# A change to a kernel

A Trainium2 kernel in raw Bass. Each change is traced through the code before it is run; then its result is given, and at the end why.

## The inputs

The reference program's inputs, by name, type and shape:

~~~text
x: float32 [4, 256, 128]
ctx_1024: float32 [4, 1601, 128]
mask_Bx1xSxS2_ff0: float32 [4, 1, 256, 1601]
L0_xattn_Wq: float32 [128, 128]
L0_xattn_bq: float32 [128]
L0_xattn_Wk: float32 [128, 128]
L0_xattn_bk: float32 [128]
L0_xattn_Wv: float32 [128, 128]
L0_xattn_bv: float32 [128]
L0_xattn_Wo: float32 [128, 128]
L0_xattn_bo: float32 [128]
L0_ffn_Wp: float32 [128, 128]
L0_ffn_sim_matrix: float32 [8, 128]
L0_ffn_temperature: float32 []
L0_ffn_W1: float32 [8, 128, 512]
L0_ffn_b1: float32 [8, 512]
L0_ffn_W2: float32 [8, 512, 128]
L0_ffn_b2: float32 [8, 128]
~~~

## The kernel

This version passes the check below. Parts that the changes do not touch are left out, as marked.

~~~python
from contextlib import ExitStack
import concourse.bass as bass
from concourse import mybir
ALU = mybir.AluOpType
ACT = mybir.ActivationFunctionType
AX_X = mybir.AxisListType.X
F32 = mybir.dt.float32
BF16 = mybir.dt.bfloat16
U32 = mybir.dt.uint32
P = 128
LN_EPS = 1e-5
L2_EPS = 1e-12
MASK_SCALE = -1e9
PARTS = 3
TERMS = [(0, 0), (0, 1), (0, 2), (1, 0), (1, 1), (2, 0)]
LAG = 2
def layer(nc, x, ctx_kv, mask, Wq, bq, Wk, bk, Wv, bv, Wo, bo, Wp, sim, temp, W1, b1, W2, b2, out):
    B, S, D = x.shape
    KV = ctx_kv.shape[1]
    E, _, F = W1.shape
    H = 16
    HD = D // H
    HG = 4
    PAIRS = H // 2
    PR = 2 * HD
    CROW = len(TERMS) * PR
    KROWS = CROW + PARTS
    NCH = -(-KV // P)
    KEYS = [min(P, KV - c * P) for c in range(NCH)]
    SLOTS = HG * NCH
    TT = S // P
    NT = B * TT
    FC = F // P
    EF = E * FC
    GW = D + E
    INV_SQRT_D = float(D) ** -0.5
    BANK = 512
    NK4 = -(-NCH // 4)
    NM2 = -(-NCH // 2)
    MB = 3
    before = [("bias", 0, 0)] + [("ctxT", 0, i) for i in range(NK4)] + [("kT", 0, i) for i in range(NK4)] + \
        [("xnT0", 0, i) for i in range(NT // 4)] + [("q", 0, i) for i in range(B * S // BANK)] + \
        [("shift", 0, 0)] + [("v", 0, i) for i in range(NK4)] + [("maskT", 0, i) for i in range(NM2)] + \
        [("simT", 0, 0), ("WpT", 0, 0), ("WpSim", 0, 0)]
    during = [(1, "v", 0, 2), (3, "v", 0, 3), (4, "oT", -1, 3), (5, "ctxT", 1, 0), (6, "onT", -1, 0),
              (7, "ctxT", 1, 1), (8, "wo", -1, 0), (9, "ctxT", 1, 2), (10, "ctxT", 1, 3), (11, "xnT", -1, 0),
              (12, "kT", 1, 0), (13, "gate", -1, 0), (14, "kT", 1, 1), (15, "kT", 1, 2), (16, "kT", 1, 3),
              (17, "combT", -1, 0), (18, "oT", 0, 0), (19, "b2", -1, 0), (24, "shift", 1, 0), (31, "oT", 0, 1),
              (40, "maskT", 1, 0), (42, "maskT", 1, 1), (43, "oT", 0, 2), (44, "maskT", 1, 2),
              (45, "v", 1, 0), (46, "maskT", 1, 3), (48, "maskT", 1, 4), (49, "v", 1, 1), (50, "maskT", 1, 5),
              (51, "maskT", 1, 6)]
    after = [("oT", B - 1, 3), ("onT", B - 1, 0), ("wo", B - 1, 0), ("xnT", B - 1, 0), ("gate", B - 1, 0),
             ("combT", B - 1, 0), ("b2", B - 1, 0)]
    BY_SCALAR = ("ctxT", "kT", "maskT", "onT")
    HALF = E // 2
    UPS = HALF * FC // 2
    DOWNS = HALF * TT
    BURST = [20, 36]
    DOWN = [21, 37]
    steps = list(before)
    at_slot = {}
    for b in range(B):
        for slot, kind, rel, part in during:
            if 0 <= b + rel < B and (kind, b + rel, part) not in before:
                at_slot[b, slot] = (len(steps), kind, b + rel, part)
                steps.append((kind, b + rel, part))
    first_after = len(steps)
    steps += after
    number = {s: n for n, s in enumerate(steps)}
    by_scalar = [sum(k in BY_SCALAR for k, _, _ in steps[:n + 1]) for n in range(len(steps))]
    by_vector = [n + 1 - by_scalar[n] for n in range(len(steps))]
    with ExitStack() as ctx:
        def sb(name, shape, dt=F32):
            return ctx.enter_context(nc.sbuf_tensor(name, shape, dt))
        def psum(name, shape):
            return ctx.enter_context(nc.psum_tensor(name, shape, F32))
        def sem(name):
            return ctx.enter_context(nc.semaphore(name))
        xs = sb("xs", [P, NT, D])
        ctx_nat = sb("ctx_nat", [P, NCH, D])
        mask_nat = sb("mask_nat", [P, MB, TT, 2 * P])
        maskT = sb("maskT", [P, NCH, S])
        ctxT = sb("ctxT", [P, KV])
        kT = sb("kT", [P, KV])
        kpart = [sb(f"kpart{i}", [P, KV], BF16) for i in range(PARTS)]
# ... lines 86 to 95 left out
        bv_all, bo_all = sb("bv_all", [P, D]), sb("bo_all", [P, D])
# ... lines 97 to 99 left out
        sim_rows = sb("sim_rows", [E, D])
        simT = sb("simT", [P, E])
        tiny = sb("tiny", [P, 16])
# ... lines 103 to 106 left out
        half = sb("half", [P, 2])
# ... lines 108 to 116 left out
        shift = sb("shift", [H, S])
# ... lines 118 to 121 left out
        onT = sb("onT", [P, S])
# ... lines 123 to 128 left out
        junk = sb("junk", [P, D])
# ... lines 130 to 143 left out
        qrest = xn1
        flat16 = flat.bitcast(BF16)
        qpart = [flat16[:, (4 + i) * B * S:(5 + i) * B * S] for i in range(PARTS)]
        w2_16 = w2[:, :, :].rearrange("p a d -> p (a d)").bitcast(BF16)
        qhalf = [w2_16[:, 2 * i * B * S:2 * (i + 1) * B * S].rearrange("p (b a s) -> p b a s", b=B, a=2)
                 for i in range(PARTS)]
# ... lines 150 to 154 left out
        def bank_of(n):
            return free[n % len(free)] if n < len(before) else misc
        def used_before(n):
            if n < len(before):
                return n - len(free) if n >= len(free) else None
            return n - 1
        x_in, w_in, ctx_in, w1_in, w2_in = (sem(n) for n in ("x_in", "w_in", "ctx_in", "w1_in", "w2_in"))
        mask_in = [sem(f"mask_in{i}") for i in range(MB)]
        k_in, q_in = sem("k_in"), sem("q_in")
        ks_in = [sem(f"ks_in{i}") for i in range(HG)]
        qs_in = [sem(f"qs_in{i}") for i in range(HG)]
        shift_in = sem("shift_in")
        out_done = sem("out_done")
        consts = sem("consts")
        pool_step = sem("pool_step")
        dve_step = sem("dve_step")
        zeroed = sem("zeroed")
        misc_full = sem("misc_full")
        act_took = sem("act_took")
        dve_took = sem("dve_took")
        scored = sem("scored")
        masked_done = sem("masked_done")
# ... lines 177 to 181 left out
        xn1_ready = sem("xn1_ready")
        kstat_done = sem("kstat_done")
        ksplit_done = sem("ksplit_done")
        qhalf_ready = sem("qhalf_ready")
# ... lines 186 to 189 left out
        sq_pool = sem("sq_pool")
# ... lines 191 to 198 left out
        sn_ready = sem("sn_ready")
        rsim_ready = sem("rsim_ready")
        block = ctx.enter_context(nc.Block())
        def rows(a, rep):
            return bass.AP(a.tensor, a.offset, [[0, rep]] + [list(d) for d in a.ap])
        @block.sync
        def _(sp):
            def load_ctx(b):
                full = (NCH - 1) * P
                if b > 0:
                    sp.wait_ge(misc_full, number["ctxT", b - 1, NK4 - 1] + 1)
                sp.dma_start(ctx_nat[:, 0:NCH - 1, :],
                             ctx_kv[b, 0:full, :].rearrange("(c p) d -> p c d", p=P)).then_inc(ctx_in, 16)
                sp.dma_start(ctx_nat[0:KEYS[-1], NCH - 1, :], ctx_kv[b, full:KV, :]).then_inc(ctx_in, 16)
            def load_mask(b, i0, i1):
                for i in range(i0, i1):
                    n = b * NM2 + i
                    if n >= MB:
                        sp.wait_ge(misc_full, number["maskT", (n - MB) // NM2, (n - MB) % NM2] + 1)
                    k0, k1 = 2 * i * P, min(2 * (i + 1) * P, KV)
                    sp.dma_start(mask_nat[:, n % MB, :, 0:k1 - k0],
                                 mask[b, 0].rearrange("(t p) k -> p t k", p=P)[:, :, k0:k1]).then_inc(mask_in[n % MB], 16)
            def stack_keys(b, hg):
                sp.wait_ge(ksplit_done, b + 1)
                if b > 0:
                    sp.wait_ge(scored, (b - 1) * SLOTS + (hg + 1) * NCH)
                for pair in (2 * hg, 2 * hg + 1):
                    for t, (kp, _) in enumerate(TERMS):
                        sp.dma_start(kstack[t * PR:(t + 1) * PR, pair, :],
                                     kpart[kp][pair * PR:(pair + 1) * PR, :]).then_inc(ks_in[hg], 16)
            def place_shift(b):
                sp.wait_ge(shift_ready, b + 1)
                for i in range(PARTS):
                    sp.dma_start(qstack[CROW + i:CROW + i + 1, b].rearrange("o p a s -> o (p a) s"),
                                 shift_part[i][:, :]).then_inc(shift_in, 16)
            load_ctx(0)
            sp.dma_start(wk[:, :], Wk).then_inc(k_in, 16)
            sp.dma_start(bias_rows[0:EF, :], b1.rearrange("e (c p) -> (e c) p", p=P)).then_inc(k_in, 16)
            sp.dma_start(bias_rows[EF:EF + 1, :], rows(bq, 1)).then_inc(k_in, 16)
            sp.dma_start(bias_rows[EF + 1:EF + 2, :], rows(bk, 1)).then_inc(k_in, 16)
            load_mask(0, 0, MB)
            stack_keys(0, 0)
            place_shift(0)
            stack_keys(0, 1)
            load_mask(0, MB, NM2)
            stack_keys(0, 2)
            stack_keys(0, 3)
            for b in range(B):
                if b == 0:
                    sp.dma_start(w1[:, :, :], W1.rearrange("e d f -> d e f")).then_inc(w1_in, 16)
                    for hg in range(HG):
                        sp.wait_ge(qs_in[hg], 16 * 2 * len(TERMS))
                    sp.dma_start(w2[:, :, :], W2.rearrange("e (c p) d -> p (e c) d", p=P)).then_inc(w2_in, 16)
                    load_ctx(1)
                if b + 1 < B:
                    stack_keys(b + 1, 0)
                    stack_keys(b + 1, 1)
                    if b + 2 < B:
                        load_ctx(b + 2)
                    place_shift(b + 1)
                    stack_keys(b + 1, 2)
                    load_mask(b + 1, 0, NM2)
                    stack_keys(b + 1, 3)
                if b > 0:
                    sp.wait_ge(result_ready, b)
                    sp.dma_start(out[b - 1].rearrange("(t p) d -> p t d", p=P),
                                 xs[:, (b - 1) * TT:b * TT, :]).then_inc(out_done, 16)
            sp.wait_ge(result_ready, B)
            sp.dma_start(out[B - 1].rearrange("(t p) d -> p t d", p=P), xs[:, (B - 1) * TT:, :]).then_inc(out_done, 16)
            sp.wait_ge(out_done, 16 * B)
        @block.gpsimd
        def _(pool):
            chain = [0]
            def link(ins):
                chain[0] += 1
                ins.then_inc(pool_step, 1)
                pool.wait_ge(pool_step, chain[0])
# ... lines 276 to 291 left out
            def split_keys(b):
                pool.wait_ge(act_took, by_scalar[number["kT", b, NK4 - 1]])
                if b > 0:
                    pool.wait_ge(ks_in[HG - 1], 16 * 2 * len(TERMS) * b)
                link(nc.gpsimd.tensor_copy(kpart[0][:, :], kT[:, :]))
                pool.wait_ge(kstat_done, b + 1)
                link(nc.gpsimd.tensor_tensor(kT[:, :], kT[:, :], kpart[0][:, :], ALU.subtract))
                link(nc.gpsimd.tensor_copy(kpart[1][:, :], kT[:, :]))
                nc.gpsimd.tensor_tensor(kpart[2][:, :], kT[:, :], kpart[1][:, :],
                                        ALU.subtract).then_inc(ksplit_done, 1)
            pool.wait_ge(qhalf_ready, 2 * PARTS)
            for hg in range(HG):
                for pair in (2 * hg, 2 * hg + 1):
                    for t, (_, qp) in enumerate(TERMS):
                        pool.dma_start(qstack[t * PR:(t + 1) * PR, :, pair],
                                       qhalf[qp][pair * PR:(pair + 1) * PR]).then_inc(qs_in[hg], 16)
            pool.wait_ge(sq_pool, 1)
            nc.gpsimd.tensor_tensor(tiny[0:E, 3:4], tiny[0:E, 2:3], minus_half[0:E, 0:1],
                                    ALU.pow).then_inc(rsim_ready, 1)
            for b in range(B + 1):
                if b > 0:
# ... lines 313 to 315 left out
                if b > 0:
                    pool.wait_ge(sq_pool, b + 1)
                    nc.gpsimd.tensor_tensor(rnorm[:, :], sumsq[:, :], minus_half[:, 0:TT],
                                            ALU.pow).then_inc(rnorm_ready, 1)
# ... lines 320 to 322 left out
        def _(pe):
            ffn_uses = [0]
            ffn_owner = []
            def ffn_bank():
                n = ffn_uses[0]
                ffn_uses[0] += 1
                if n >= 2:
                    who, count = ffn_owner[n - 2]
                    pe.wait_ge(gelu_done if who == "gelu" else down_taken, count)
                return ffn[n % 2]
            def misc_step(n, kind, b, i):
                m = used_before(n)
                if m is not None:
                    if steps[m][0] in BY_SCALAR:
                        pe.wait_ge(act_took, by_scalar[m])
                    else:
                        pe.wait_ge(dve_took, by_vector[m])
# ... lines 340 to 345 left out
                elif kind == "xnT0":
                    pe.wait_ge(xn1_ready, 4 * (i + 1))
                    for j in range(4):
                        c = 4 * i + j
# ... lines 350 to 396 left out
                elif kind == "onT":
                    pe.wait_ge(dve_took, by_vector[number["oT", b, HG - 1]])
                    for t in range(TT):
                        last = nc.tensor.transpose(misc[:, t * P:(t + 1) * P],
                                                   onat[:, t].rearrange("p h d -> p (h d)"), ident[:, :])
                elif kind == "wo":
                    pe.wait_ge(act_took, by_scalar[number["onT", b, 0]])
                    for t in range(TT):
                        last = nc.tensor.matmul(misc[:, t * D:(t + 1) * D], onT[:, t * P:(t + 1) * P], wo[:, :],
# ... lines 406 to 410 left out
                elif kind == "gate":
                    pe.wait_ge(dve_took, by_vector[number["xnT", b, 0]])
                    for t in range(TT):
                        last = nc.tensor.matmul(misc[:, t * GW:(t + 1) * GW], xn2T[:, t * P:(t + 1) * P], wg[:, :],
# ... lines 415 to 419 left out
                elif kind == "b2":
                    pe.wait_ge(dve_took, by_vector[number["combT", b, 0]])
                    for t in range(TT):
                        last = nc.tensor.matmul(misc[:, t * D:(t + 1) * D], combT[:, t * P:(t + 1) * P],
                                                b2_rows[:, :], start=True, stop=True)
                last.then_inc(misc_full, 1)
            def scores(b, hg, ch):
                g = b * SLOTS + hg * NCH + ch
                if ch == 0:
                    pe.wait_ge(ks_in[hg], 16 * 2 * len(TERMS) * (b + 1))
                    if b == 0:
                        pe.wait_ge(qs_in[hg], 16 * 2 * len(TERMS))
                    if hg == 0:
                        pe.wait_ge(shift_in, 16 * PARTS * (b + 1))
                if g >= 2:
                    pe.wait_ge(masked_done, g - 1)
                k = KEYS[ch]
                for j in range(2):
                    pair = 2 * hg + j
                    last = nc.tensor.matmul(score[g % 2][0:k, j * BANK:(j + 1) * BANK],
                                            kstack[:, pair, ch * P:ch * P + k],
                                            qstack[:, b, pair].rearrange("r a s -> r (a s)"),
                                            start=True, stop=True)
                last.then_inc(scored, 1)
            def values(g):
                b, hg, ch = g // SLOTS, g % SLOTS // NCH, g % NCH
                if ch == 0 and g > 0:
                    pe.wait_ge(pv_taken, g // NCH)
                pe.wait_ge(exp_done, g + 1)
                k = KEYS[ch]
                for j in range(4):
                    last = nc.tensor.matmul(pv[32 * j:32 * j + HD + 1, 0:S], vals[0:k, ch, 4 * hg + j, :],
                                            probs[0:k, g % 2, j * S:(j + 1) * S], start=(ch == 0),
                                            stop=(ch == NCH - 1), tile_position=(0, 32 * j))
                last.then_inc(pv_done, 1)
            def up(b, h):
                if b == 0 and h == 0:
                    pe.wait_ge(w1_in, 16)
                for i in range(0, HALF * FC, 2):
                    bank = ffn_bank()
                    for j in range(2):
                        e, c = h * HALF + (i + j) // FC, (i + j) % FC
                        last = nc.tensor.matmul(bank[:, j * S:(j + 1) * S], w1[:, e, c * P:(c + 1) * P], xn2T[:, :],
                                                start=True, stop=True)
                    last.then_inc(ffn_full, 1)
                    ffn_owner.append(("gelu", (2 * b + h) * UPS + i // 2 + 1))
            def down(b, h, u):
                e, t = u // TT, u % TT
                if u == 0:
                    pe.wait_ge(gelu_done, (2 * b + h + 1) * UPS)
                    if b == 0 and h == 0:
                        pe.wait_ge(w2_in, 16)
                bank = ffn_bank()
                for c in range(FC):
                    last = nc.tensor.matmul(bank[:, 0:D], hid[:, e * FC + c, t * P:(t + 1) * P],
                                            w2[:, (h * HALF + e) * FC + c, :], start=(c == 0), stop=(c == FC - 1))
                last.then_inc(ffn_full, 1)
                ffn_owner.append(("down", (2 * b + h) * DOWNS + u + 1))
            for n, (kind, b, i) in enumerate(before):
                misc_step(n, kind, b, i)
                pe.wait_ge(zeroed, 1)
            pe.wait_ge(act_took, by_scalar[len(before) - 1])
            pe.wait_ge(dve_took, by_vector[len(before) - 1])
            for b in range(B):
                for slot in range(SLOTS):
                    g = b * SLOTS + slot
                    scores(b, slot // NCH, slot % NCH)
                    if g >= LAG:
                        values(g - LAG)
                    if (b, slot) in at_slot:
                        misc_step(*at_slot[b, slot])
                    for h in range(2):
                        if b > 0 and slot == BURST[h]:
                            up(b - 1, h)
                        if b > 0 and slot in range(DOWN[h], DOWN[h] + 2 * DOWNS, 2):
                            down(b - 1, h, (slot - DOWN[h]) // 2)
            for g in range(B * SLOTS - LAG, B * SLOTS):
                values(g)
            for n in range(first_after, len(steps)):
                misc_step(n, *steps[n])
# ... lines 500 to 507 left out
        def _(act):
            def misc_step(n, kind, b, i):
                misc = bank_of(n)
                if kind in BY_SCALAR:
                    act.wait_ge(misc_full, n + 1)
                if kind == "ctxT":
                    if b > 0 and i == 0:
                        act.wait_ge(misc_full, number["v", b - 1, NK4 - 1] + 1)
                    k0, k1 = i * BANK, min((i + 1) * BANK, KV)
                    nc.scalar.activation(ctxT[:, k0:k1], misc[:, 0:k1 - k0], ACT.Copy).then_inc(act_took, 1)
                elif kind == "kT":
                    if b > 0 and i == 0:
                        act.wait_ge(ksplit_done, b)
                    elif b == 0 and i == 0:
                        act.wait_ge(dve_took, 1)
                    k0, k1 = i * BANK, min((i + 1) * BANK, KV)
                    nc.scalar.activation(kT[:, k0:k1], misc[:, 0:k1 - k0], ACT.Identity,
                                         bias=bias_cols[:, EF + 1:EF + 2]).then_inc(act_took, 1)
                elif kind == "maskT":
                    c0, c1 = 2 * i, min(2 * i + 2, NCH)
                    k = KEYS[c1 - 1]
                    nc.scalar.activation(maskT[0:k, c0:c1, :].rearrange("p c s -> p (c s)"),
                                         misc[0:k, 0:(c1 - c0) * S], ACT.Copy, scale=MASK_SCALE).then_inc(act_took, 1)
                elif kind == "onT":
                    nc.scalar.activation(onT[:, :], misc[:, 0:S], ACT.Copy).then_inc(act_took, 1)
                elif kind == "gate":
                    act.wait_ge(misc_full, n + 1)
                    for t in range(TT):
                        nc.scalar.activation(junk[:, :], misc[:, t * GW:t * GW + D], ACT.Square,
                                             accum_out=sumsq[:, t:t + 1]).then_inc(sq_done, 1)
                        act.wait_ge(sq_done, b * TT + t + 1)
            def weigh(b):
                act.wait_ge(diff_ready, b + 1)
                nc.scalar.activation(ediff[:, :], diff[:, :], ACT.Exp).then_inc(ediff_ready, 1)
            def exps(g):
                k = KEYS[g % NCH]
                act.wait_ge(masked_done, g + 1)
                if g >= 2:
                    act.wait_ge(pv_done, g - 1)
                nc.scalar.activation(probs[0:k, g % 2, :], masked[0:k, g % 2, :], ACT.Exp).then_inc(exp_done, 1)
            def gelus(b, h):
                if b > 0 or h > 0:
                    act.wait_ge(ffn_full, (2 * b + h) * (UPS + DOWNS))
                for n in range(UPS):
                    use = (2 * b + h) * (UPS + DOWNS) + n
                    act.wait_ge(ffn_full, use + 1)
                    for j in range(2):
                        i = 2 * n + j
                        k = h * HALF * FC + i
                        last = nc.scalar.activation(hid[:, i, :], ffn[use % 2][:, j * S:(j + 1) * S], ACT.Gelu,
                                                    bias=bias_cols[:, k:k + 1])
                    last.then_inc(gelu_done, 1)
            act.dma_start(xs[:, :, :], x.rearrange("b (t p) d -> p (b t) d", p=P)).then_inc(x_in, 16)
            act.dma_start(wq[:, :], Wq).then_inc(q_in, 16)
            for dst, src in ((wv[:, :], Wv), (bv_all[:, :], rows(bv, P)), (bo_all[:, :], rows(bo, P)),
                             (b2_rows[:, :], b2), (sim_rows[:, :], sim), (wp[:, :], Wp), (wo[:, :], Wo),
                             (tiny[:, 0:1], bass.AP(temp.tensor, temp.offset, [[0, P], [1, 1]]))):
                act.dma_start(dst, src).then_inc(w_in, 16)
            for n, (kind, b, i) in enumerate(before):
                misc_step(n, kind, b, i)
            for b in range(B):
                for slot in range(SLOTS):
                    exps(b * SLOTS + slot)
                    if (b, slot) in at_slot:
                        misc_step(*at_slot[b, slot])
                    if b > 0 and slot == 14:
                        weigh(b - 1)
                    if b > 0 and slot in BURST:
                        gelus(b - 1, BURST.index(slot))
            for n in range(first_after, len(steps)):
                misc_step(n, *steps[n])
            weigh(B - 1)
            gelus(B - 1, 0)
            gelus(B - 1, 1)
        @block.vector
        def _(dve):
            chain = [0]
            def link(ins):
                chain[0] += 1
                ins.then_inc(dve_step, 1)
                dve.wait_ge(dve_step, chain[0])
            def moments_of(tile, n):
                link(nc.vector.bn_stats(stats[:, n, :], tile))
                link(nc.vector.bn_aggr(moments[:, n, :], stats[:, n, :]))
            def split_keys_first():
                dve.wait_ge(act_took, by_scalar[number["kT", 0, NK4 - 1]])
                link(nc.vector.tensor_copy(kpart[0][:, :], kT[:, :]))
                link(nc.vector.tensor_tensor(kT[:, :], kT[:, :], kpart[0][:, :], ALU.subtract))
                link(nc.vector.tensor_copy(kpart[1][:, :], kT[:, :]))
                nc.vector.tensor_tensor(kpart[2][:, :], kT[:, :], kpart[1][:, :],
                                        ALU.subtract).then_inc(ksplit_done, 1)
            def key_extremes(b):
                dve.wait_ge(act_took, by_scalar[number["kT", b, NK4 - 1]])
                nc.vector.tensor_reduce(kmax[:, :], kT[:, :], AX_X, ALU.max,
                                        apply_absolute_value=True).then_inc(kstat_done, 1)
            def bound(b):
                dve.wait_ge(kstat_done, b + 1)
                link(nc.vector.tensor_scalar(ub[:, :], qs[:, b * S:(b + 1) * S], kmax[:, :], None, ALU.mult))
                nc.vector.scalar_tensor_tensor(out=ub[:, :], in0=ub[:, :], scalar=-1.0, in1=ub[:, :],
                                               op0=ALU.mult, op1=ALU.max).then_inc(ub_ready, 1)
            def misc_step(n, kind, b, i):
                if kind in BY_SCALAR:
# ... lines 610 to 614 left out
                elif kind == "xnT0":
                    nc.vector.tensor_copy(xn1T[:, i * BANK:(i + 1) * BANK], misc[:, :]).then_inc(dve_took, 1)
                elif kind == "q":
                    if i == 0:
                        dve.wait_ge(dve_took, 1)
                    sl = slice(i * BANK, (i + 1) * BANK)
                    nc.vector.tensor_scalar(qs[:, sl], misc[:, :], bias_cols[:, EF:EF + 1], INV_SQRT_D, ALU.add,
                                            ALU.mult).then_inc(dve_took, 1)
                    if i == B * S // BANK - 1:
                        dve.wait_ge(dve_took, by_vector[n])
                        link(nc.vector.tensor_copy(qpart[0], qs[:, :]))
                        link(nc.vector.tensor_tensor(qrest, qs[:, :], qpart[0], ALU.subtract))
                        link(nc.vector.tensor_copy(qpart[1], qrest))
                        link(nc.vector.tensor_tensor(qpart[2], qrest, qpart[1], ALU.subtract))
                        for part in range(PARTS):
                            for a in range(2):
                                nc.vector.tensor_scalar(
                                    qhalf[part][:, :, a, :], qpart[part].rearrange("p (b s) -> p b s", b=B),
                                    half[:, a:a + 1], None, ALU.mult).then_inc(qhalf_ready, 1)
                elif kind == "v":
                    c0, c1 = 4 * i, min(4 * i + 4, NCH)
                    k = KEYS[c1 - 1]
                    w = c1 - c0
                    bvv = bv_all[0:k, :].rearrange("p (h d) -> p h d", d=HD)
                    bvv = bass.AP(bvv.tensor, bvv.offset, [list(bvv.ap[0]), [0, w]] + [list(d) for d in bvv.ap[1:]])
                    nc.vector.tensor_tensor(vals[0:k, c0:c1, :, 0:HD],
                                            misc[0:k, 0:w * D].rearrange("p (c h d) -> p c h d", c=w, d=HD),
                                            bvv, ALU.add).then_inc(dve_took, 1)
                elif kind == "shift":
                    if b > 0:
                        dve.wait_ge(shift_in, 16 * PARTS * b)
                    nc.vector.tensor_copy(shift[:, :], misc[0:H, 0:S]).then_inc(dve_took, 1)
                    dve.wait_ge(dve_took, by_vector[n])
                    link(nc.vector.tensor_copy(shift_part[0][:, :], shift[:, :]))
                    link(nc.vector.tensor_tensor(shift[:, :], shift[:, :], shift_part[0][:, :], ALU.subtract))
                    link(nc.vector.tensor_copy(shift_part[1][:, :], shift[:, :]))
                    nc.vector.tensor_tensor(shift_part[2][:, :], shift[:, :], shift_part[1][:, :],
                                            ALU.subtract).then_inc(shift_ready, 1)
                elif kind == "simT":
                    nc.vector.tensor_copy(simT[:, :], misc[:, 0:E]).then_inc(dve_took, 1)
                elif kind == "WpT":
                    nc.vector.tensor_copy(wg[:, 0:D], misc[:, 0:D]).then_inc(dve_took, 1)
                elif kind == "WpSim":
                    nc.vector.tensor_copy(wg[:, D:GW], misc[:, 0:E]).then_inc(dve_took, 1)
                elif kind == "oT":
                    o = misc[:, 0:S].rearrange("p (t r) -> p t r", r=32)
                    link(nc.vector.reciprocal(rsum[:, :], o[:, :, HD]))
                    if i == 0 and b > 0:
                        dve.wait_ge(misc_full, number["onT", b - 1, 0] + 1)
                    r = bass.AP(rsum[:, :].tensor, rsum[:, :].offset,
                                [list(rsum[:, :].ap[0]), [4, TT], [1, 4], [0, HD]])
                    nc.vector.tensor_tensor(onat[:, :, 4 * i:4 * i + 4, :],
                                            misc[:, 0:S].rearrange("p (t j r) -> p t j r", t=TT, r=32)[:, :, :, 0:HD],
                                            r, ALU.mult).then_inc(dve_took, 1)
                elif kind == "wo":
                    at = slice(b * TT, (b + 1) * TT)
                    nc.vector.tensor_tensor(xs[:, at, :], xs[:, at, :],
                                            misc[:, 0:TT * D].rearrange("p (t d) -> p t d", t=TT),
                                            ALU.add).then_inc(dve_took, 1)
                    dve.wait_ge(dve_took, by_vector[n])
                    for t in range(TT):
                        moments_of(xs[:, b * TT + t, :], t)
                    nc.vector.tensor_scalar(var_eps[:, 0:TT], moments[:, 0:TT, 1], LN_EPS, None,
                                            ALU.add).then_inc(ve_ready, 1)
                elif kind == "xnT":
                    nc.vector.tensor_copy(xn2T[:, :], misc[:, 0:S]).then_inc(dve_took, 1)
                elif kind == "gate":
                    dve.wait_ge(sq_done, TT * (b + 1))
                    nc.vector.tensor_copy(graw[:, :, :], misc[:, 0:TT * GW].rearrange(
                        "p (t g) -> p t g", t=TT)[:, :, D:GW]).then_inc(dve_took, 1)
                    nc.vector.tensor_scalar(sumsq[:, :], sumsq[:, :], L2_EPS ** 2, None, ALU.max).then_inc(sq_pool, 1)
                elif kind == "combT":
                    nc.vector.tensor_copy(combT[:, :], misc[0:E, 0:S]).then_inc(dve_took, 1)
                elif kind == "b2":
                    at = slice(b * TT, (b + 1) * TT)
                    nc.vector.tensor_tensor(xs[:, at, :], xs[:, at, :],
                                            misc[:, 0:TT * D].rearrange("p (t d) -> p t d", t=TT),
                                            ALU.add).then_inc(dve_took, 1)
            def normalise(b):
                dve.wait_ge(rstd_ready, b + 2)
                for t in range(TT):
                    last = nc.vector.tensor_scalar(xn2[:, t, :], xs[:, b * TT + t, :], moments[:, t, 0:1],
                                                   rstd[:, t:t + 1], ALU.subtract, ALU.mult)
                    if t < TT - 1:
                        link(last)
                last.then_inc(xn2_ready, 1)
            def choose(b):
                dve.wait_ge(rnorm_ready, b + 1)
                for t in range(TT):
                    link(nc.vector.tensor_scalar(gsc[:, t, :], graw[:, t, :], rnorm[:, t:t + 1], tiny[:, 1:2],
                                                 ALU.mult, ALU.mult))
                    link(nc.vector.max(top[:, t, :], gsc[:, t, :]))
                    link(nc.vector.max_index(topi[:, t, :], top[:, t, :], gsc[:, t, :]))
                link(nc.vector.tensor_copy(topf[:, :, :], topi[:, :, :]))
                nc.vector.tensor_tensor(diff[:, :], top[:, :, 1], top[:, :, 0], ALU.subtract).then_inc(diff_ready, 1)
            def combine(b):
                dve.wait_ge(ediff_ready, b + 1)
                link(nc.vector.tensor_scalar(den[:, :], ediff[:, :], 1.0, None, ALU.add))
                link(nc.vector.reciprocal(p1[:, :], den[:, :]))
                link(nc.vector.tensor_tensor(p2[:, :], ediff[:, :], p1[:, :], ALU.mult))
                for t in range(TT):
                    link(nc.vector.tensor_scalar(hot[:, :], iota8[:, :], topf[:, t, 0:1], p1[:, t:t + 1],
                                                 ALU.is_equal, ALU.mult))
                    link(nc.vector.tensor_scalar(comb[:, t, :], iota8[:, :], topf[:, t, 1:2], p2[:, t:t + 1],
                                                 ALU.is_equal, ALU.mult))
                    link(nc.vector.tensor_tensor(comb[:, t, :], comb[:, t, :], hot[:, :], ALU.add))
                dve.sem_inc(comb_ready, 1)
            def add_mask(g):
                b, ch = g // SLOTS, g % NCH
                k = KEYS[ch]
                dve.wait_ge(scored, g + 1)
                if g % SLOTS < NCH:
                    dve.wait_ge(act_took, by_scalar[number["maskT", b, ch // 2]])
                if g >= 2:
                    dve.wait_ge(exp_done, g - 1)
                m = maskT[0:k, ch, :]
                m4 = bass.AP(m.tensor, m.offset, [list(m.ap[0]), [0, 4], list(m.ap[1])])
                nc.vector.tensor_tensor(masked[0:k, g % 2, :].rearrange("p (h s) -> p h s", h=4),
                                        score[g % 2][0:k, :].rearrange("p (h s) -> p h s", h=4), m4,
                                        ALU.add).then_inc(masked_done, 1)
            def take_values(hgn):
                dve.wait_ge(pv_done, (hgn + 1) * NCH)
                if hgn > 0:
                    dve.wait_ge(misc_full, number["oT", (hgn - 1) // HG, (hgn - 1) % HG] + 1)
                nc.vector.tensor_copy(osum[:, :], pv[:, 0:S]).then_inc(pv_taken, 1)
            def take_down(b, h, u):
                e, t = h * HALF + u // TT, u % TT
                use = (2 * b + h) * (UPS + DOWNS) + UPS + u
                dve.wait_ge(ffn_full, use + 1)
                taken = (2 * b + h) * DOWNS + u
                if h == 0 and u == 0:
                    dve.wait_ge(dve_took, by_vector[number["b2", b, 0]])
                if taken > 0:
                    dve.wait_ge(down_taken, taken)
                n2 = b * TT + t
                nc.vector.scalar_tensor_tensor(out=xs[:, n2, :], in0=ffn[use % 2][:, 0:D], scalar=comb[:, t, e:e + 1],
                                               in1=xs[:, n2, :], op0=ALU.mult, op1=ALU.add).then_inc(down_taken, 1)
            link(nc.vector.memset(vals[:, :, :, HD:HD + 1], 1.0))
            nc.vector.memset(pv[:, :], 0.0).then_inc(zeroed, 1)
            dve.wait_ge(x_in, 16)
            for n in range(NT):
                nc.vector.bn_stats(stats[:, n, :], xs[:, n, :]).then_inc(dve_step, 1)
            chain[0] += NT
            for n in range(NT):
                dve.wait_ge(dve_step, chain[0] - NT + n + 1)
                nc.vector.bn_aggr(moments[:, n, :], stats[:, n, :]).then_inc(dve_step, 1)
            chain[0] += NT
            dve.wait_ge(dve_step, chain[0])
            nc.vector.tensor_scalar(var_eps[:, :], moments[:, :, 1], LN_EPS, None, ALU.add).then_inc(ve_ready, 1)
            misc_step(0, *steps[0])
            dve.wait_ge(consts, 3)
# ... lines 766 to 768 left out
                                             AX_X, ALU.add))
            dve.wait_ge(rstd_ready, 1)
            for n in range(NT):
                nc.vector.tensor_scalar(xn1[:, n * D:(n + 1) * D], xs[:, n, :], moments[:, n, 0:1],
                                        rstd[:, n:n + 1], ALU.subtract, ALU.mult).then_inc(xn1_ready, 1)
            for n, (kind, b, i) in enumerate(before):
                if kind == "shift":
                    key_extremes(0)
                    split_keys_first()
                    bound(0)
                if kind == "v" and i == 0:
                    dve.wait_ge(w_in, 16 * 8)
                if kind == "simT":
                    link(nc.vector.reciprocal(tiny[:, 1:2], tiny[:, 0:1]))
                    link(nc.vector.tensor_tensor(junk[0:E, :], sim_rows[:, :], sim_rows[:, :], ALU.mult))
                    link(nc.vector.tensor_reduce(tiny[0:E, 4:5], junk[0:E, :], AX_X, ALU.add))
                    nc.vector.tensor_scalar(tiny[0:E, 2:3], tiny[0:E, 4:5], L2_EPS ** 2, None,
                                            ALU.max).then_inc(sq_pool, 1)
                    xv = xs[:, :, :]
                    bov = bass.AP(bo_all[:, :].tensor, bo_all[:, :].offset,
                                  [list(bo_all[:, :].ap[0]), [0, NT], [1, D]])
                    dve.wait_ge(xn1_ready, NT)
                    link(nc.vector.tensor_tensor(xv, xv, bov, ALU.add))
                    dve.wait_ge(rsim_ready, 1)
                    nc.vector.tensor_scalar(sim_rows[:, :], sim_rows[:, :], tiny[0:E, 3:4], None,
                                            ALU.mult).then_inc(sn_ready, 1)
                if n > 0:
                    misc_step(n, kind, b, i)
            dve.wait_ge(consts, 4)
            for b in range(B):
                for slot in range(SLOTS):
                    g = b * SLOTS + slot
                    if slot % NCH == LAG and g > LAG:
                        take_values(g // NCH - 1)
                    add_mask(g)
                    if (b, slot) in at_slot:
                        misc_step(*at_slot[b, slot])
                    if b + 1 < B and slot == 20:
                        key_extremes(b + 1)
                        bound(b + 1)
                    if b > 0:
                        if slot == 10:
                            normalise(b - 1)
                        if slot == 14:
                            choose(b - 1)
                        if slot == 16:
                            combine(b - 1)
# ... lines 816 to 834 left out
_INS = ["x", "ctx_1024", "mask_Bx1xSxS2_ff0", "L0_xattn_Wq", "L0_xattn_bq", "L0_xattn_Wk", "L0_xattn_bk",
        "L0_xattn_Wv", "L0_xattn_bv", "L0_xattn_Wo", "L0_xattn_bo", "L0_ffn_Wp", "L0_ffn_sim_matrix",
        "L0_ffn_temperature", "L0_ffn_W1", "L0_ffn_b1", "L0_ffn_W2", "L0_ffn_b2"]
def kernel(**inputs):
# ... lines 839 to 844 left out
    for name in _INS:
# ... lines 846 to 849 left out
        args.append(nc.dram_tensor(f"in_{name}_dram", a.shape, _mybir.dt.from_np(a.dtype), kind="ExternalInput").ap())
    shape = inputs["x"].shape
    args.append(nc.dram_tensor("out_0_dram", shape, _mybir.dt.float32, kind="ExternalOutput").ap())
# ... lines 853 to 856 left out
~~~

## The check

Each version is built for the chip and then run in the instruction-level simulator with its race detector on. The run must end, and the outputs must be finite and agree with the reference within bounds. A version can fail by a data race, a semaphore race, a deadlock, NaN or inf, wrong values, a read of memory that it has not written, or a refusal by the build. The simulator fills memory that was never written with NaN and refuses most reads of bytes that still belong to an earlier tile.

## Change 1, to the kernel above

~~~diff
--- before.py
+++ after.py
@@ -40,8 +40,9 @@
     MB = 3
     before = [("bias", 0, 0)] + [("ctxT", 0, i) for i in range(NK4)] + [("kT", 0, i) for i in range(NK4)] + \
         [("xnT0", 0, i) for i in range(NT // 4)] + [("q", 0, i) for i in range(B * S // BANK)] + \
-        [("shift", 0, 0)] + [("v", 0, i) for i in range(NK4)] + [("maskT", 0, i) for i in range(NM2)] + \
-        [("simT", 0, 0), ("WpT", 0, 0), ("WpSim", 0, 0)]
+        [("shift", 0, 0)] + [("v", 0, i) for i in range(NK4)] + [("maskT", 0, i) for i in range(MB)]
+    first_batch = [(1 + i, "maskT", 0, MB + i) for i in range(NM2 - MB)] + \
+        [(27, "simT", 0, 0), (29, "WpT", 0, 0), (32, "WpSim", 0, 0)]
     during = [(1, "v", 0, 2), (3, "v", 0, 3), (4, "oT", -1, 3), (5, "ctxT", 1, 0), (6, "onT", -1, 0),
               (7, "ctxT", 1, 1), (8, "wo", -1, 0), (9, "ctxT", 1, 2), (10, "ctxT", 1, 3), (11, "xnT", -1, 0),
               (12, "kT", 1, 0), (13, "gate", -1, 0), (14, "kT", 1, 1), (15, "kT", 1, 2), (16, "kT", 1, 3),
@@ -60,7 +61,7 @@
     steps = list(before)
     at_slot = {}
     for b in range(B):
-        for slot, kind, rel, part in during:
+        for slot, kind, rel, part in (first_batch if b == 0 else []) + during:
             if 0 <= b + rel < B and (kind, b + rel, part) not in before:
                 at_slot[b, slot] = (len(steps), kind, b + rel, part)
                 steps.append((kind, b + rel, part))
@@ -161,6 +162,7 @@
         x_in, w_in, ctx_in, w1_in, w2_in = (sem(n) for n in ("x_in", "w_in", "ctx_in", "w1_in", "w2_in"))
         mask_in = [sem(f"mask_in{i}") for i in range(MB)]
         k_in, q_in = sem("k_in"), sem("q_in")
+        kcopy_done, krest_done, qsplit_done = sem("kcopy_done"), sem("krest_done"), sem("qsplit_done")
         ks_in = [sem(f"ks_in{i}") for i in range(HG)]
         qs_in = [sem(f"qs_in{i}") for i in range(HG)]
         shift_in = sem("shift_in")
@@ -239,8 +241,8 @@
             load_mask(0, 0, MB)
             stack_keys(0, 0)
             place_shift(0)
+            load_mask(0, MB, NM2)
             stack_keys(0, 1)
-            load_mask(0, MB, NM2)
             stack_keys(0, 2)
             stack_keys(0, 3)
             for b in range(B):
@@ -256,8 +258,8 @@
                     if b + 2 < B:
                         load_ctx(b + 2)
                     place_shift(b + 1)
+                    load_mask(b + 1, 0, NM2)
                     stack_keys(b + 1, 2)
-                    load_mask(b + 1, 0, NM2)
                     stack_keys(b + 1, 3)
                 if b > 0:
                     sp.wait_ge(result_ready, b)
@@ -483,11 +485,11 @@
             for b in range(B):
                 for slot in range(SLOTS):
                     g = b * SLOTS + slot
+                    if (b, slot) in at_slot:
+                        misc_step(*at_slot[b, slot])
                     scores(b, slot // NCH, slot % NCH)
                     if g >= LAG:
                         values(g - LAG)
-                    if (b, slot) in at_slot:
-                        misc_step(*at_slot[b, slot])
                     for h in range(2):
                         if b > 0 and slot == BURST[h]:
                             up(b - 1, h)
@@ -565,15 +567,30 @@
                 act.dma_start(dst, src).then_inc(w_in, 16)
             for n, (kind, b, i) in enumerate(before):
                 misc_step(n, kind, b, i)
+                if kind == "kT" and i == NK4 - 1:
+                    act.wait_ge(act_took, by_scalar[n])
+                    nc.scalar.activation(kpart[0][:, :], kT[:, :], ACT.Copy).then_inc(kcopy_done, 1)
+                if kind == "q" and i == B * S // BANK - 1:
+                    act.wait_ge(qsplit_done, 1)
+                    for part in range(PARTS):
+                        for a in range(2):
+                            nc.scalar.activation(qhalf[part][:, :, a, :],
+                                                 qpart[part].rearrange("p (b s) -> p b s", b=B), ACT.Copy,
+                                                 scale=half[:, a:a + 1]).then_inc(qhalf_ready, 1)
+                if kind == "shift":
+                    act.wait_ge(krest_done, 1)
+                    nc.scalar.activation(kpart[1][:, :], kT[:, :], ACT.Copy).then_inc(kcopy_done, 1)
             for b in range(B):
                 for slot in range(SLOTS):
-                    exps(b * SLOTS + slot)
                     if (b, slot) in at_slot:
                         misc_step(*at_slot[b, slot])
-                    if b > 0 and slot == 14:
+                    if b * SLOTS + slot > 0:
+                        exps(b * SLOTS + slot - 1)
+                    if b > 0 and slot == 15:
                         weigh(b - 1)
                     if b > 0 and slot in BURST:
                         gelus(b - 1, BURST.index(slot))
+            exps(B * SLOTS - 1)
             for n in range(first_after, len(steps)):
                 misc_step(n, *steps[n])
             weigh(B - 1)
@@ -590,10 +607,11 @@
                 link(nc.vector.bn_stats(stats[:, n, :], tile))
                 link(nc.vector.bn_aggr(moments[:, n, :], stats[:, n, :]))
             def split_keys_first():
-                dve.wait_ge(act_took, by_scalar[number["kT", 0, NK4 - 1]])
-                link(nc.vector.tensor_copy(kpart[0][:, :], kT[:, :]))
-                link(nc.vector.tensor_tensor(kT[:, :], kT[:, :], kpart[0][:, :], ALU.subtract))
-                link(nc.vector.tensor_copy(kpart[1][:, :], kT[:, :]))
+                dve.wait_ge(kcopy_done, 1)
+                dve.wait_ge(kstat_done, 1)
+                nc.vector.tensor_tensor(kT[:, :], kT[:, :], kpart[0][:, :], ALU.subtract).then_inc(krest_done, 1)
+                bound(0)
+                dve.wait_ge(kcopy_done, 2)
                 nc.vector.tensor_tensor(kpart[2][:, :], kT[:, :], kpart[1][:, :],
                                         ALU.subtract).then_inc(ksplit_done, 1)
             def key_extremes(b):
@@ -625,12 +643,7 @@
                         link(nc.vector.tensor_copy(qpart[0], qs[:, :]))
                         link(nc.vector.tensor_tensor(qrest, qs[:, :], qpart[0], ALU.subtract))
                         link(nc.vector.tensor_copy(qpart[1], qrest))
-                        link(nc.vector.tensor_tensor(qpart[2], qrest, qpart[1], ALU.subtract))
-                        for part in range(PARTS):
-                            for a in range(2):
-                                nc.vector.tensor_scalar(
-                                    qhalf[part][:, :, a, :], qpart[part].rearrange("p (b s) -> p b s", b=B),
-                                    half[:, a:a + 1], None, ALU.mult).then_inc(qhalf_ready, 1)
+                        nc.vector.tensor_tensor(qpart[2], qrest, qpart[1], ALU.subtract).then_inc(qsplit_done, 1)
                 elif kind == "v":
                     c0, c1 = 4 * i, min(4 * i + 4, NCH)
                     k = KEYS[c1 - 1]
@@ -719,6 +732,20 @@
                                                  ALU.is_equal, ALU.mult))
                     link(nc.vector.tensor_tensor(comb[:, t, :], comb[:, t, :], hot[:, :], ALU.add))
                 dve.sem_inc(comb_ready, 1)
+            def norm_sim():
+                link(nc.vector.reciprocal(tiny[:, 1:2], tiny[:, 0:1]))
+                link(nc.vector.tensor_tensor(junk[0:E, :], sim_rows[:, :], sim_rows[:, :], ALU.mult))
+                link(nc.vector.tensor_reduce(tiny[0:E, 4:5], junk[0:E, :], AX_X, ALU.add))
+                nc.vector.tensor_scalar(tiny[0:E, 2:3], tiny[0:E, 4:5], L2_EPS ** 2, None,
+                                        ALU.max).then_inc(sq_pool, 1)
+                bov = bass.AP(bo_all[:, :].tensor, bo_all[:, :].offset,
+                              [list(bo_all[:, :].ap[0]), [0, NT], [1, D]])
+                dve.wait_ge(xn1_ready, NT)
+                link(nc.vector.tensor_tensor(xs[:, :, :], xs[:, :, :], bov, ALU.add))
+            def scale_sim():
+                dve.wait_ge(rsim_ready, 1)
+                nc.vector.tensor_scalar(sim_rows[:, :], sim_rows[:, :], tiny[0:E, 3:4], None,
+                                        ALU.mult).then_inc(sn_ready, 1)
             def add_mask(g):
                 b, ch = g // SLOTS, g % NCH
                 k = KEYS[ch]
@@ -775,23 +802,8 @@
                 if kind == "shift":
                     key_extremes(0)
                     split_keys_first()
-                    bound(0)
                 if kind == "v" and i == 0:
                     dve.wait_ge(w_in, 16 * 8)
-                if kind == "simT":
-                    link(nc.vector.reciprocal(tiny[:, 1:2], tiny[:, 0:1]))
-                    link(nc.vector.tensor_tensor(junk[0:E, :], sim_rows[:, :], sim_rows[:, :], ALU.mult))
-                    link(nc.vector.tensor_reduce(tiny[0:E, 4:5], junk[0:E, :], AX_X, ALU.add))
-                    nc.vector.tensor_scalar(tiny[0:E, 2:3], tiny[0:E, 4:5], L2_EPS ** 2, None,
-                                            ALU.max).then_inc(sq_pool, 1)
-                    xv = xs[:, :, :]
-                    bov = bass.AP(bo_all[:, :].tensor, bo_all[:, :].offset,
-                                  [list(bo_all[:, :].ap[0]), [0, NT], [1, D]])
-                    dve.wait_ge(xn1_ready, NT)
-                    link(nc.vector.tensor_tensor(xv, xv, bov, ALU.add))
-                    dve.wait_ge(rsim_ready, 1)
-                    nc.vector.tensor_scalar(sim_rows[:, :], sim_rows[:, :], tiny[0:E, 3:4], None,
-                                            ALU.mult).then_inc(sn_ready, 1)
                 if n > 0:
                     misc_step(n, kind, b, i)
             dve.wait_ge(consts, 4)
@@ -800,9 +812,13 @@
                     g = b * SLOTS + slot
                     if slot % NCH == LAG and g > LAG:
                         take_values(g // NCH - 1)
-                    add_mask(g)
                     if (b, slot) in at_slot:
                         misc_step(*at_slot[b, slot])
+                    add_mask(g)
+                    if b == 0 and slot == 12:
+                        norm_sim()
+                    if b == 0 and slot == 25:
+                        scale_sim()
                     if b + 1 < B and slot == 20:
                         key_extremes(b + 1)
                         bound(b + 1)
~~~

### Trace

1. Hunks in the diff's order.
- `before` now ends at `maskT` parts 0..MB-1. New `first_batch` holds the remaining batch-0 mask parts at slots 1 onward, and `simT`, `WpT`, `WpSim` at slots 27, 29, 32.
- The loop that fills `at_slot` and `steps` walks `first_batch + during` for b=0.
- Three new semaphores: `kcopy_done`, `krest_done`, `qsplit_done`.
- SP: `load_mask` moves ahead of one `stack_keys`, for batch 0 and for later batches.
- PE: `misc_step` moves ahead of `scores` and `values` in a slot.
- ACT: copies into `kpart[0]`, `kpart[1]` and `qhalf`. `misc_step` comes first in a slot, `exps` lags by one slot, `weigh` moves to slot 15, and one `exps` follows the loop.
- DVE: `split_keys_first` keeps the subtractions, with `bound(0)` inside it. The q split ends in `qsplit_done`. `norm_sim` and `scale_sim` run at slots 12 and 25, and `misc_step` precedes `add_mask`.

2. Sizes. `during` names `maskT` parts 0 to 6 and `ctxT` parts 0 to 3, so NM2=7 and NK4=4. NCH is then 13 or 14. `("oT", 0, 2)` at slot 43 must follow the `take_values` at slot LAG+3*NCH, which is 41 for NCH=13 and 44 for NCH=14. So NCH=13 and SLOTS=52. With MB=3, `first_batch` is maskT 3, 4, 5, 6 at slots 1, 2, 3, 4, then the three at 27, 29, 32. `load_ctx(1)` is called without a guard, so B is at least 2.

3. Does a key in `at_slot` collide at b=0? `(1,"v",0,2)` and `(3,"v",0,3)` are skipped, since `before` holds every v part of batch 0. `(4,"oT",-1,3)` is skipped by `0 <= b + rel`. Slots 27, 29 and 32 are unused in `during`. No entry is overwritten.

4. Key split on ACT. The wait `act.wait_ge(act_took, by_scalar[n])` covers the four kT writes before `kpart[0]` is written. DVE waits `kcopy_done` 1 and `kstat_done` 1 before it overwrites kT. ACT waits `krest_done` before it reads kT into `kpart[1]`, and DVE waits `kcopy_done` 2 before `kpart[2]`. Each read follows its writer through a completion increment. `bound(0)` runs before the wait for 2, so `ub_ready` needs nothing from that second copy. Closed.

5. `qhalf` on ACT. `qsplit_done` is raised by the last subtraction, and the earlier parts are ordered by `link`. `half` was read by DVE after `consts` reached 3 in the passing code, and ACT gets that order through `qsplit_done`. Six increments meet `pool.wait_ge(qhalf_ready, 2 * PARTS)`. ACT reads and writes SBUF here, with a [P,1] scale, which the Trainium skill's ScalarE page allows. Closed.

6. Mask parts in the first slots. SP loads part 3 after maskT 0 raises `misc_full`, and part 6 after maskT 3, which PE runs at slot 1. `stack_keys(0, 1)` now waits behind that, but is needed only at slot 13. ACT runs the slot-1 mask copy before `exps(0)`, and PE's `values(0)` at slot 2 needs only `exps(0)`, issued in ACT's slot 1. `add_mask(6)` needs part 3, taken in slot 1, and `add_mask(12)` needs part 6, taken in slot 4. Slots 0 to 4 go through.

7. Numbering. A step's number is `len(steps)` at its append, in list order and not slot order. With L = len(before), b=0 gives:
- maskT 3..6: numbers L to L+3, slots 1 to 4.
- simT L+4 (slot 27), WpT L+5 (slot 29), WpSim L+6 (slot 32).
- then the first accepted entry of `during`, `(5,"ctxT",1,0)`: number L+7, slot 5.

Nothing printed sorts the list. `during` alone is ascending in slot, so before the change numbers and execution agreed. Now number L+7 runs at slot 5, before L+4 to L+6.

8. Does anything rely on that order? On PE at slot 5, `misc_step(L+7, "ctxT", 1, 0)` computes `used_before(n)`, which returns `n - 1` = L+6, WpSim. That kind is not in `BY_SCALAR`, so PE executes `pe.wait_ge(dve_took, by_vector[m])`. `by_vector[L+6]` counts every vector step from 0 to L+6, with simT, WpT and WpSim among them. The vector branches printed raise `dve_took` once per step. At slot 5 only the vector steps of `before` have run, so the count is three short.

9. Can DVE supply the three? Its simT copy is in its slot 27. To get there it must pass `add_mask(5)`, which waits `scored >= 6`. PE issues `scores` for slot 5 after the blocked `misc_step`, because that hunk moved the step ahead. So `scored` stays at 5. Even past that, simT's copy would need PE's simT matmul at slot 27, behind the same blocked wait.

10. Other engines. ACT at slot 5 waits `misc_full >= L+8` for its ctxT copy, while only L+4 increments have happened. SP and GpSimd raise neither `dve_took` nor `scored` in the printed code. The cycle is PE on `dve_took`, DVE on `scored`, ACT on `misc_full`. The Trainium skill's hang page lists an unsatisfiable set of semaphore waits as a cause of hangs.

11. Remaining places. `norm_sim` at slot 12 and `scale_sim` at slot 25 lie beyond the stop. `exps` with its lag covers slots 0 to 50 in the loop and the last one after it. Nothing there comes before slot 5.

12. Lines of `misc_step` are partly left out, but the wait on step n-1 is printed ahead of the gap. No race was found in the prelude or slots 0 to 4. The forecast is a hang in slot 5 of batch 0, on every schedule, because step numbers no longer follow execution order.

Verdict before the run: it deadlocks (chance of passing: 3 in 100).

### Result

The version deadlocked.

~~~text
DeadlockException: Deadlock detected!
simulate(): machine quiescent with 6 timeline(s) still parked — deadlock:
  Core 0: DVE waits for PE, PE waits for DVE.
  Core 0: DVE is stuck at I-4435 (EventSemaphore, just before kernel.py:759): scored (Sem130) is 5 and must be >= 6. PE I-669 (Matmult, kernel.py:441) would add 1, but comes 6 instructions after I-662, where PE is stuck; 202 more instructions would add to it.
  Core 0: PE is stuck at I-662 (EventSemaphore, just before kernel.py:362): dve_took (Sem129) is 10 and must be >= 13. DVE I-4495 (TensorTensor, kernel.py:679) would add 1, but comes 33 instructions after I-4435, where DVE is stuck; 53 more instructions would add to it.
  Core 0: PL is stuck at I-440 (TensorTensor, kernel.py:311): sq_pool (Sem145) is 0 and must be >= 1. DVE I-4471 (TensorScalarPtr, kernel.py:739) would add 1, but comes 19 instructions after I-4435, where DVE is stuck; 4 more instructions would add to it.
  Core 0: SP is stuck at I-135 (EventSemaphore, just before kernel.py:229): ksplit_done (Sem139) is 1 and must be >= 2. PL I-450 (TensorTensor, kernel.py:302) would add 1, but comes 6 instructions after I-440, where PL is stuck; 2 more instructions would add to it.
  Core 0: ACT is stuck at I-3375 (EventSemaphore, just before kernel.py:519): misc_full (Sem127) is 25 and must be >= 29. PE I-666 (Matmult, kernel.py:362) would add 1, but comes 4 instructions after I-662, where PE is stuck; 102 more instructions would add to it.
~~~

## Trying a fix

Steps 7 and 8 found it. PE's `dve_took` 10 of 13 lacks simT, WpT and WpSim, numbered before ctxT; DVE's `scored` 5 of 6 closes the cycle. Sorting restores slot numbering. Separately, ACT's moved `misc_step` needs its lost `masked_done` order before overwriting `maskT`.

~~~diff
--- before.py
+++ after.py
@@ -62,5 +62,5 @@
     at_slot = {}
     for b in range(B):
-        for slot, kind, rel, part in (first_batch if b == 0 else []) + during:
+        for slot, kind, rel, part in sorted((first_batch if b == 0 else []) + during):
             if 0 <= b + rel < B and (kind, b + rel, part) not in before:
                 at_slot[b, slot] = (len(steps), kind, b + rel, part)
@@ -529,4 +529,6 @@
                     c0, c1 = 2 * i, min(2 * i + 2, NCH)
                     k = KEYS[c1 - 1]
+                    if b > 0:
+                        act.wait_ge(masked_done, b * SLOTS - NCH + c1)
                     nc.scalar.activation(maskT[0:k, c0:c1, :].rearrange("p c s -> p (c s)"),
                                          misc[0:k, 0:(c1 - c0) * S], ACT.Copy, scale=MASK_SCALE).then_inc(act_took, 1)
~~~

Sorted entries make each previous step earlier in slot order. The added wait protects the last batch-0 mask reads: slot 40 waits for 41 adds, slot 51 for 52. Those adds need only exps 38 and 49, issued by ACT slots 39 and 50, so no cycle appears. Left-out dependencies of the moved simT, WpT and WpSim steps, or another ordering lost by the reordered loops, remain the main risk. Chance of passing: 86 in 100.

The patched version passed the check.

The pass confirms that slot-order numbering clears the deadlock; on a chip the patched version was not run. The sort cures the fault and keeps the new schedule. The `masked_done` wait, which no run tested alone, holds ACT back before `exps(39)`. Moving the lagged `exps` ahead of `misc_step` would not replace it, since `exps(39)` waits for `add_mask(39)` and not for `add_mask(40)`. "need only exps 38 and 49" is false: `add_mask` also waits `dve.wait_ge(scored, g + 1)`.

## Why change 1 failed

A step's number serves both as a wait count and as a position, so it has to rise with execution order. The rule comes from the code: `len(steps)` at append and `return n - 1` in `used_before`. Before the change simT, WpT and WpSim stood in `before`, and `during` ascends in slot. A chip would hang too: the waits are unsatisfiable, and the Trainium skill's hang page names that as a cause (not run).

The trace in hindsight. The forecast was right, and steps 7 to 9 decided it. Steps 10 and 11 hold false sentences. Step 11: "`exps` with its lag covers slots 0 to 50 in the loop". The loop reaches g = B*SLOTS - 2, at least 102 with B at least 2 and SLOTS = 52. Its "Nothing there comes before slot 5" is false too: ACT's slots 1 to 4 issue `exps(0)` to `exps(3)`. Step 10 puts ACT in the cycle, but the message's cycle is PE and DVE alone; ACT is only stuck behind PE. None of this changes the verdict.

Step 11 also passed over batch 1's `maskT` copies. At slot 40 of batch 0 ACT used to run `exps(40)` first, after `add_mask(40)`. With the change it has waited only for `add_mask(38)`, while `add_mask(39)` and `add_mask(40)` still read the parts that it overwrites. No printed wait covers them. The left-out PE lines cannot cover `add_mask(40)`, because PE now issues the scores that it needs only after that `maskT` step. No run reached that slot without the added wait. Step 5's order for `half` rests partly on left-out lines that write it. The first run confirms step 6 for slots 0 to 4; the patched version's pass covers `norm_sim` and `scale_sim` as well.

To carry over. When steps are appended from a second list to a schedule whose index doubles as a semaphore count, check that the index still rises with execution order, by working out what the first out-of-order step waits for.
